# A change to a kernel

A Trainium2 kernel in Tile. Each change is traced through the code before it is run; then its result is given, and at the end why.

## The kernel

This version passes the check below. Parts that the changes do not touch are left out, as marked.

~~~python
from contextlib import ExitStack
import concourse.bass as bass
import concourse.tile as tile
from concourse import mybir
from concourse.bass import ds
from concourse.masks import make_identity
from concourse._compat import with_exitstack
F32 = mybir.dt.float32
I32 = mybir.dt.int32
BF16 = mybir.dt.bfloat16
FP16 = mybir.dt.float16
F32R = mybir.dt.float32r
AF = mybir.ActivationFunctionType
ALU = mybir.AluOpType
AX = mybir.AxisListType
ENG = mybir.EngineType
P = 128
D = 64
L = 3
T = 4
CH = T * P
BIG = 1.0e30
M_INIT = -1.0e20
NONE = 1.0e6
EPS = 1e-5
W = 32
BITS = 5
FAR = 2.0**100
GS = 4
LB = 4
FB = 4
BW = 4
SL = 16
WINDOWS = 22
SLOTS = WINDOWS * SL
BINS = 25
KEYED = 12
PART = SLOTS - 2 * P
REST = P - PART
TURN = 4
GC = 16
ROWS = 8
STRIDE = W // 2
BACK = 8
PAIRS = (P // (2 * SL), WINDOWS // 2, WINDOWS // 2)
LEAD = 8
REACH = (392, 416, 456, CH)
def slot(j):
    return j % 2 * (LB // 2) + j // 2
# ... lines 50 to 69 left out
):
    nc = tc.nc
    N = out.shape[0]
    NB = x.shape[0] // P
    NC = dst.shape[0]
    GS = 4
    groups = [(g, min(GS, NB - g)) for g in range(0, NB, GS)]
    J = -(-NC * NB // P)
    const = ctx.enter_context(tc.tile_pool(name="const", bufs=1))
    dram = ctx.enter_context(tc.tile_pool(name="dram", bufs=1, space=bass.MemoryType.DRAM))
    state = ctx.enter_context(tc.tile_pool(name="state", bufs=1))
    psum = ctx.enter_context(tc.tile_pool(name="psum", bufs=2, space=bass.MemoryType.PSUM))
    def ps(tag):
        return psum.tile([P, 512], F32, tag=tag, name=f"ps_{tag}")
    ident = const.tile([P, P], F32, name="ident")
    make_identity(nc, ident)
    wcat = const.tile([D, L, 3 * D], F32, name="wcat")
    bcat = const.tile([P, L, 3 * D], F32, name="bcat")
# ... lines 88 to 91 left out
    wq = const.tile([D, L, D], F32, name="wq")
    nc.sync.dma_start(wq, Wq.rearrange("l i o -> i l o"))
    bqT = const.tile([D, L], F32, name="bqT")
    with nc.allow_non_contiguous_dma(reason="three columns"):
        nc.scalar.dma_start(bqT, bq.rearrange("l o -> o l"))
    we = const.tile([D, L, D], F32, name="we")
    nc.sync.dma_start(we, We.rearrange("l i o -> i l o"))
    ev = const.tile([P, L, D], F32, name="ev")
    nc.sync.dma_start(ev[D:P], We.rearrange("l i o -> i l o"))
    eq = const.tile([D, L, P], F32, name="eq")
# ... lines 102 to 107 left out
    gb = const.tile([P, L - 1, 2, D], F32, name="gb")
    nc.scalar.dma_start(gb[:, :, 0, :], gamma.partition_broadcast(P))
    nc.scalar.dma_start(gb[:, :, 1, :], beta.partition_broadcast(P))
    eps = const.tile([P, 1], F32, name="eps")
    nc.vector.memset(eps, EPS)
    src_sb = const.tile([P, NC * T], I32, name="src_sb")
    nc.scalar.dma_start(src_sb, src)
    y = state.tile([P, NB, D], F32, name="y")
    nc.sync.dma_start(y, x.rearrange("(b p) d -> p b d", p=P))
    sk = state.tile([P, NB, D], F32, name="sk")
    qq = state.tile([P, NB * P], F32, name="qq")
    acc = state.tile([P, NB * P], F32, name="acc")
    meta = state.tile([P, NB, 3], F32, name="meta")
    pairs = dram.tile([P * J, 2], I32, name="pairs")
    n_pairs = const.tile([1, 1], I32, name="n_pairs")
    with tc.tile_pool(name="plan", bufs=1) as plan:
        NK = -(-NC // P)
        rows = plan.tile([P, NK, CH], I32, name="rows")
        first = plan.tile([P, NK], F32, name="first")
        last = plan.tile([P, NK], F32, name="last")
# ... lines 128 to 135 left out
        base = plan.tile([P, NB], F32, name="base")
        nc.gpsimd.iota(base, pattern=[[P, NB]], base=0, channel_multiplier=0, allow_small_or_imprecise_dtypes=True)
        chunk = plan.tile([P, NK], F32, name="chunk")
        nc.gpsimd.iota(chunk, pattern=[[P, NK]], base=0, channel_multiplier=1, allow_small_or_imprecise_dtypes=True)
        c_lo = plan.tile([P, NK], F32, name="c_lo")
        nc.vector.tensor_scalar(c_lo, chunk, -NONE, None, ALU.add)
        c_hi = plan.tile([P, NK], F32, name="c_hi")
        nc.vector.tensor_scalar(c_hi, chunk, 1.0, None, ALU.add)
        p_lo, p_hi = ps("a"), ps("s")
        for k in range(NK):
            has = plan.tile([P, NB], F32, tag="has", bufs=2, name="has")
            nc.vector.tensor_scalar(has, base, first[:, k : k + 1], None, ALU.is_gt)
            nc.vector.scalar_tensor_tensor(has, base, last[:, k : k + 1], has, ALU.is_le, ALU.mult)
            for col, p in ((c_lo, p_lo), (c_hi, p_hi)):
                m = plan.tile([P, NB], F32, tag="m", bufs=4, name="m")
                nc.vector.tensor_scalar(m, has, col[:, k : k + 1], None, ALU.mult)
                nc.tensor.transpose(p[:NB, k * P : (k + 1) * P], m, ident)
        span = plan.tile([NB, 3], F32, name="span")
# ... lines 154 to 158 left out
        ones = plan.tile([NB, P], F32, name="ones")
        nc.vector.memset(ones, 1.0)
        spread = plan.tile([NB, 2, P], F32, name="spread")
        nc.vector.tensor_scalar(spread[:, 0, :], ones, span[:, 0:1], None, ALU.mult)
        nc.vector.tensor_scalar(spread[:, 1, :], ones, span[:, 2:3], None, ALU.mult)
        upto = plan.tile([NB, NB], F32, name="upto")
# ... lines 165 to 171 left out
        end = plan.tile([P, NB], F32, name="end")
        nc.vector.tensor_copy(end, p_end[:, :NB])
        shift = plan.tile([P, NB], F32, name="shift")
        nc.vector.tensor_copy(shift, p_first[:, :NB])
        step = plan.tile([P, NB], F32, name="step")
# ... lines 177 to 179 left out
        pair = plan.tile([P, J], F32, name="pair")
        nc.gpsimd.iota(pair, pattern=[[1, J]], base=0, channel_multiplier=J, allow_small_or_imprecise_dtypes=True)
        of_b = plan.tile([P, J], F32, name="of_b")
        nc.vector.memset(of_b, 0.0)
        of_c = plan.tile([P, J], F32, name="of_c")
        nc.vector.tensor_scalar(of_c, pair, shift[:, 0:1], None, ALU.add)
        for b in range(NB - 1):
            past = plan.tile([P, J], F32, tag="past", bufs=2, name="past")
# ... lines 188 to 190 left out
        both = plan.tile([P, J, 2], I32, name="both")
# ... lines 192 to 204 left out
    def norm(pool, t, i):
        stat = pool.tile([P, NB], F32, tag="stat", name="stat", bufs=2)
        sq = pool.tile([P, NB, D], F32, tag="sq", name="sq", bufs=1)
# ... lines 208 to 211 left out
        var = pool.tile([P, NB], F32, tag="stat", name="var", bufs=2)
# ... lines 213 to 219 left out
    for layer in range(L):
        table = dram.tile([NB * P, 2 * D], F32, name=f"table{layer}")
        with tc.tile_pool(name=f"node{layer}", bufs=2) as work:
            for g, n in groups:
# ... lines 224 to 226 left out
                xT = work.tile([D, GS * P], F32, name="xT")
# ... lines 228 to 230 left out
                qT = work.tile([D, GS * P], F32, name="qT")
# ... lines 232 to 235 left out
                kv = work.tile([P, GS, 2 * D], F32, name="kv")
# ... lines 237 to 254 left out
        with tc.tile_pool(name=f"ahead{layer}", bufs=1) as ahead, tc.tile_pool(name=f"edge{layer}", bufs=2) as work:
# ... lines 256 to 277 left out
            def attend(pipe, iv, loaded):
# ... lines 279 to 286 left out
                cur = work.tile([P, 3], F32, name="cur", bufs=3)
                nc.vector.tensor_copy(cur, meta[:, ds(b, 1), :])
                q = work.tile([P, P], F32, name="q", bufs=3)
# ... lines 290 to 293 left out
                featT = work.tile([P, CH], F32, name="featT")
# ... lines 295 to 297 left out
                score = work.tile([P, CH], F32, name="score")
                nc.vector.tensor_scalar(score, to, cur[:, 0:1], -BIG, ALU.not_equal, ALU.mult)
                new = work.tile([P, 2], F32, name="new", bufs=3)
# ... lines 301 to 310 left out
                neg = work.tile([P, 1], F32, name="neg", bufs=3)
                nc.vector.tensor_scalar(neg, new[:, 0:1], -1.0, None, ALU.mult)
                keep = work.tile([P, 1], F32, name="keep", bufs=3)
                nc.scalar.activation(keep, cur[:, 1:2], AF.Exp, bias=neg)
                total_p = work.tile([P, 1], F32, name="total_p", bufs=3)
                prob = work.tile([P, CH], F32, name="prob")
# ... lines 317 to 320 left out
                probT = work.tile([P, CH], F32, name="probT")
# ... lines 322 to 334 left out
        with tc.tile_pool(name=f"post{layer}", bufs=2) as work:
            inv = work.tile([P, NB], F32, name="inv", bufs=1)
            nc.vector.tensor_scalar(inv, meta[:, :, 2], 1.0e-30, None, ALU.max)
            nc.vector.reciprocal(inv, inv)
            for g, n in groups:
                w = work.tile([P, GS, P], F32, name="w")
# ... lines 341 to 349 left out
                wT = work.tile([P, GS * P], F32, name="wT")
# ... lines 351 to 365 left out
    with tc.tile_pool(name="end", bufs=1) as work:
        x0 = work.tile([P, NB, D], F32, name="x0")
        nc.sync.dma_start(x0, x.rearrange("(b p) d -> p b d", p=P))
        top = work.tile([P, NB], F32, name="top")
        nc.vector.tensor_reduce(top, y, AX.X, ALU.max)
        nc.vector.tensor_tensor(y, y, top.unsqueeze(2).to_broadcast([P, NB, D]), ALU.subtract)
        ex = work.tile([P, NB, D], F32, name="ex")
        nc.scalar.activation(ex, y, AF.Exp)
        lse = work.tile([P, NB], F32, name="lse")
# ... lines 375 to 404 left out
):
    nc = tc.nc
    N = out.shape[0]
    NB = x.shape[0] // P
    NC = dst.shape[0]
    NK = -(-NC // P)
    R = P + 2
    end = max(0, NB - 2)
    groups = [(g, min(GS, end - g)) for g in range(0, end, GS)] + [(end, NB - end)]
    done = []
    for g, n in groups:
        f = min(1.0, (g + n) * P / N)
        slack = 1.0 + 6.0 * (NC * CH * f * (1.0 - f)) ** 0.5 / CH
# ... lines 418 to 425 left out
    const = ctx.enter_context(tc.tile_pool(name="const", bufs=1))
    dram = ctx.enter_context(tc.tile_pool(name="dram", bufs=1, space=bass.MemoryType.DRAM))
    state = ctx.enter_context(tc.tile_pool(name="state", bufs=1))
    psum = ctx.enter_context(tc.tile_pool(name="psum", bufs=2, space=bass.MemoryType.PSUM))
    inputs = ctx.enter_context(tc.tile_pool(name="inputs", bufs=1))
    picks = ctx.enter_context(tc.tile_pool(name="picks", bufs=3))
    feats = ctx.enter_context(tc.tile_pool(name="feats", bufs=FB))
    turns = ctx.enter_context(tc.tile_pool(name="turns", bufs=1))
    ahead = ctx.enter_context(tc.tile_pool(name="ahead", bufs=3))
    work = ctx.enter_context(tc.tile_pool(name="work", bufs=2))
    small = ctx.enter_context(tc.tile_pool(name="small", bufs=3))
    gates = ctx.enter_context(tc.tile_pool(name="gates", bufs=8 * LB))
    nodes = ctx.enter_context(tc.tile_pool(name="nodes", bufs=2))
    first_layer = ctx.enter_context(ExitStack())
    sorts = first_layer.enter_context(tc.tile_pool(name="sorts", bufs=2))
    def ps(tag):
        return psum.tile([P, 512], F32, tag=tag, name=f"ps_{tag}", bufs={"a": 2, "x": 2}.get(tag, 1))
    NT = NC // LB
    U0 = LEAD
    assert 2 * (WINDOWS - 1) + BW < NB <= 2 * BINS and NT % TURN == 0 and U0 % TURN == 0 and REST * LB == P
    EARLY = -(-(2 * (2 * PAIRS[0] - 1) + BW) // GS) * GS
    rows_now = inputs.tile([P, NB, D], F32, name="rows_now")
    halves = {0: inputs.tile([P, EARLY, 2, D], F32R, name="halves")}
    start = turns.tile([P, NK * CH], F32, name="start")
    def placed(layer, k):
        return k < NT and (layer > 0 or k >= U0)
    eaS = dram.tile([NC, D, CH], F32, name="eaS")
    eaP = dram.tile([NT, P, LB * T * D], F32, name="eaP")
    toS = dram.tile([NT, P, CH], BF16, name="toS")
    keyS = dram.tile([KEYED, NT // TURN + 1, TURN, LB, 2 * SL], FP16, name="keyS")
    xts = [x] + [dram.tile([NB * P, D], F32, name=f"x{i}") for i in range(1, L)]
    HEAD = U0 * LB * T
    src_a = const.tile([P, HEAD], I32, name="src_a")
    nc.sync.dma_start(src_a, src[:, :HEAD])
    src_b = const.tile([P, NC * T], I32, name="src_b")
    loaded, spares = {}, {}
    def fetch(layer, k):
        c0, m = batches[k]
        feat = feats.tile([P, LB * T * 2 * D], F32, name="feat")
        if placed(layer, k):
            nc.sync.dma_start(feat[:, LB * T * D :], eaP[k])
        if layer or placed(layer, k):
            feat = feat.rearrange("p (h c t d) -> p c t h d", h=2, c=LB, d=D)
        else:
# ... lines 470 to 476 left out
        if layer and placed(layer, k):
            spares[layer, k] = later.tile([P, D], F32, name="few", bufs=FB + 1)
    def rows_wanted(layer, k):
        m = batches[k][1]
        if not placed(layer, k):
            return [(c, t) for c in range(m) for t in range(T)]
        if not layer:
            return [(c, t) for c in range(m) for t in range(1, T)]
        return [(None, 0)] + [(c, T - 1) for c in range(m)]
    def indices(layer, k, c, t):
        if not placed(layer, k):
            return (src_a if not layer and k < U0 else src_b), k * LB * T + c * T + t
        return src_b, k * LB * T + (LB - 1 if c is None else t * LB + c)
    def take(layer, k, c, t, index):
        nc.gpsimd.indirect_dma_start(
            out=spares[layer, k] if c is None else loaded[layer, k][:, c, t, 0],
            out_offset=None,
            in_=xts[layer][:, :],
            in_offset=bass.IndirectOffsetOnAxis(ap=index, axis=0),
        )
    def gather_all(layer, k):
        for c, t in rows_wanted(layer, k):
            index, i = indices(layer, k, c, t)
            take(layer, k, c, t, index[:, i : i + 1])
    def settle(layer, k):
        if layer and placed(layer, k):
            for c in range(LB):
                nc.scalar.copy(
                    loaded[layer, k][PART:, c, 2, 0], spares[layer, k][c * REST : (c + 1) * REST, :]
                )
    pending = []
    def await_turn(layer, k):
        those = rows_wanted(layer, k)
        pending.extend((layer, k, c, t, k * LB + i * LB / len(those)) for i, (c, t) in enumerate(those))
    def release(layer, upto, copy=nc.vector.tensor_copy):
        while pending and pending[0][0] == layer and pending[0][4] < upto - 0.01:
            layer, k, c, t, _ = pending.pop(0)
            index, i = indices(layer, k, c, t)
            gate = gates.tile([P, 1], I32, name="gate")
            copy(gate, index[:, i : i + 1])
            take(layer, k, c, t, gate)
    ident = const.tile([P, P], F32, name="ident")
    make_identity(nc, ident)
    count = const.tile([P, 1], F32, name="count")
    nc.gpsimd.iota(count, pattern=[[0, 1]], base=0, channel_multiplier=1, allow_small_or_imprecise_dtypes=True)
    spot = const.tile([P, T], F32, name="spot")
    nc.gpsimd.iota(spot, pattern=[[P, T]], base=SLOTS, channel_multiplier=1, allow_small_or_imprecise_dtypes=True)
    ruler = const.tile([P, CH], FP16, name="ruler")
    nc.gpsimd.iota(ruler, pattern=[[1, CH]], base=0, channel_multiplier=0, allow_small_or_imprecise_dtypes=True)
    rank = const.tile([P, BW], F32, name="rank")
    nc.gpsimd.iota(rank, pattern=[[P, BW]], base=0, channel_multiplier=1, allow_small_or_imprecise_dtypes=True)
    slab = const.tile([P, BINS + 1], FP16, name="slab")
# ... lines 529 to 541 left out
    bqT = const.tile([D, L], F32, name="bqT")
    bkT = const.tile([D, L], F32, name="bkT")
# ... lines 544 to 546 left out
    ws = const.tile([D, L, D + 1], F32, name="ws")
    nc.scalar.dma_start(ws[:, :, :D], Ws.rearrange("l i o -> i l o"))
    sb = const.tile([P, L, D + 1], F32, name="sb")
    nc.scalar.dma_start(sb[:, :, :D], bs.partition_broadcast(P))
    def enter(g, n):
        y = rows_now[:, g : g + n]
        nc.sync.dma_start(y, x[g * P : (g + n) * P, :].rearrange("(j p) d -> p j d", p=P))
        return y
    def rows_of(g, n):
        y = nodes.tile([P, GS, D], F32, name="xr")[:, :n]
        nc.sync.dma_start(y, x[g * P : (g + n) * P, :].rearrange("(j p) d -> p j d", p=P))
        return y
    entered = {g: enter(g, n) for g, n in groups[:2]}
    fetch(0, 0)
    gather_all(0, 0)
    fetch(0, 1)
    await_turn(0, 1)
    spans = dram.tile([NK * P, 2], F32, name="spans")
    places = dram.tile([NC, BITS + 1, CH], BF16, name="places")
    base = const.tile([1, len(batches)], I32, name="base")
    spare_row = nodes.tile([P, 2, GS, R], F32, name="both", bufs=1).rearrange("p h j c -> p (h j c)")
    assert 5 * NC <= 4 * GS * R and NC <= GS * P
    ends = spare_row[0:1, : 2 * NC].rearrange("o (c two) -> o c two", two=2)
    span = const.tile([P, NK, 2], F32, name="span")
    low = const.tile([P, NK + 1], F32, name="low")
    tables = [dram.tile([(NB + 1) * P + BACK, R], F32, name=f"part{h}") for h in range(2)]
    empty = const.tile([P, R], F32, name="empty")
    qq = dram.tile([P, (NB + 1) * P + BACK], F32, name="qq")
    sk = state.tile([P, NB, D + 1], F32, name="sk")
    eps = const.tile([P, 1], F32, name="eps")
    def locate(k, m):
        half = CH // 2
        for i in range(2):
            at = slice(k * CH + i * half, k * CH + (i + 1) * half)
            room = nodes.tile([P, 2, GS, P], F32, name="w", bufs=1).rearrange("p h j c -> p (h j c)")
# ... lines 582 to 592 left out
    own = const.tile([P, 1], F32, name="own")
    nc.vector.tensor_copy(own, count)
    bit = const.tile([P, BITS + 1], F32, name="bit")
# ... lines 596 to 602 left out
    code = const.tile([P, P], F32, name="code")
# ... lines 604 to 611 left out
    codeT = const.tile([P, P], BF16, name="codeT")
    nc.vector.tensor_scalar(codeT, pc[:, :P], FAR, None, ALU.mult)
    tos = [const.tile([P, CH], BF16, name=f"to{i}") for i in range(2)]
# ... lines 615 to 631 left out
    fours = sorts.tile([P, 2 * T * D], F32, name="eN", bufs=1)
# ... lines 633 to 641 left out
    def mask_out(k):
        n = min(P, NC - k * P)
        nc.vector.tensor_scalar(
            start[:n, k * CH : (k + 1) * CH], rows[k][:n], float(N), low[:n, k : k + 1], ALU.min, ALU.subtract
        )
    eq = const.tile([D, L, P], F32, name="eq")
    be = const.tile([P, L], F32, name="be")
    def widen(i):
# ... lines 650 to 652 left out
        room = sorts.tile([P, 2 * T * D], F32, name="eN", bufs=1)
# ... lines 654 to 671 left out
    def judge():
# ... lines 673 to 675 left out
        odd = nodes.tile([P, GS * P], F32, name="wT", bufs=1)[0:1].bitcast(BF16)[:, : 2 * NC]
# ... lines 677 to 679 left out
        nc.vector.memset(limit, 0.0)
        for (g, n), c in zip(groups, done):
            if c < NC:
                nc.vector.memset(limit[:, c:], float((g + n) * P))
# ... lines 684 to 686 left out
        nc.vector.memset(limit, float((GS - 1) * P))
        for k in range(2, len(groups) + 1):
            nodes_ready = (groups[k][0] - 1) * P if k < len(groups) else NB * P
            nc.vector.memset(limit[:, LB * k :], float(nodes_ready))
            yield
# ... lines 692 to 707 left out
    ve = const.tile([P, L, D], F32, name="ve")
    bvb = const.tile([P, L, D], F32, name="bvb")
    gb = const.tile([P, L - 1, 2, D], F32, name="gb")
    ROW_ONE, ROW_P, ROW_H, ROW_B = BITS, BITS + 1, BITS + 2, BITS + 3
    assert NT * LB <= NC and U0 >= 1
    NG = -(-NT * LB // GC)
    few = const.tile([P, 2, NG], F32, name="few")
    fewest = const.tile([1, 2, NG], F32, name="fewest")
    worst = const.tile([1, 1], F32, name="worst")
    needs = const.tile([P, T], F32, name="needs")
    same = const.tile([P, P], BF16, name="same")
    shift = const.tile([P, BINS], FP16, name="shift")
    carry = sorts.tile([P, GC, BINS], FP16, name="carry", bufs=1)
    climb = sorts.tile([P, GC, BINS], FP16, name="climb", bufs=1)
    tri = const.tile([P, P], BF16, name="tri")
    ones = const.tile([P, P], BF16, name="ones")
    keyc = const.tile([P, LB], BF16, name="keyc")
    pickc = const.tile([P, LB], BF16, name="pickc")
    twice = const.tile([P, D], F32R, name="twice")
    kept = {0: const.tile([P, TURN * LB, P], F32R, name="kept0")}
    stamps = [const.tile([P, LB * T, W], BF16, name=f"stamp{i}") for i in range(2)]
# ... lines 729 to 742 left out
        at = [ident[:, i::W] for i in range(ROW_B + 1)]
# ... lines 744 to 749 left out
    def mark(g):
# ... lines 751 to 753 left out
        S = src_b[:, c0 * T : (c0 + m) * T]
        misc = sorts.tile([P, ROWS, GC * T], BF16, name="misc")[:, :, : m * T]
        pos = sorts.tile([P, GC * T], F32, name="pos")[:, : m * T]
        spare = sorts.tile([P, 5, GC * T], F32, name="spare", bufs=1)[:, :, : m * T]
        kinds = sorts.tile([P, T, BINS + 1, GC], FP16, name="kinds", bufs=1)[:, :, :, :m]
        counts = sorts.tile([P, 2, GC * BINS], FP16, name="bins", bufs=1)[:, :, : m * BINS]
        by = "p (c t) -> p c t"
# ... lines 761 to 809 left out
        nc.vector.tensor_scalar(flags, pc.rearrange(by, t=T), float(SL), None, ALU.is_lt)
# ... lines 811 to 818 left out
        at = pc.rearrange(by, t=T)
# ... lines 820 to 825 left out
        nc.vector.tensor_tensor(v.rearrange(by, t=T), at, needs.unsqueeze(1).to_broadcast([P, m, T]), ALU.subtract)
# ... lines 827 to 831 left out
        nc.vector.tensor_tensor(own.rearrange(by, t=T), own.rearrange(by, t=T), flags, ALU.mult)
# ... lines 833 to 859 left out
    class Move:
        def __init__(self, k, n):
            self.k, self.c0 = k, k * LB
            self.raw, self.rest, self.eT = [None, None], [None, None], [None, None]
            self.stamp = stamps[n % 2]
            self.hits = {}
        def load(self, i):
            self.raw[i] = sorts.tile([P, 2 * T * D], F32, name="raw", bufs=4)
            nc.sync.dma_start(
                self.raw[i].rearrange("p (c d) -> p c d", d=D),
                ea[self.c0 + 2 * i : self.c0 + 2 * i + 2].rearrange("c (t p) d -> p (c t) d", p=P),
            )
        def part(self, i, n):
            words = self.rest[i] if n else self.raw[i]
            return words.bitcast(BF16).rearrange("p (e two) -> p e two", two=2)[:, :, 0 if n == 2 else 1]
        def prepare(self, t, i):
            if t == 1:
                self.rest[i] = sorts.tile([P, 2 * T * D], F32, name="rest", bufs=4)
# ... lines 878 to 888 left out
        def row(self, s, i):
            t = T - 1 - s
            for c in range(2 * i, 2 * i + 2):
                hit = sorts.tile([P, REACH[t]], BF16, name=f"hit{t}", bufs=LB)
                at = self.at + c * T + t
                nc.vector.tensor_scalar(hit, ruler[:, : REACH[t]], self.pos[:, at : at + 1], None, ALU.is_equal)
                self.hits[t, c] = hit
        def products(self, ts):
            if ts[0] == T - 1:
                self.px = [ps("x") for _ in range(2)]
            for t in ts:
                for i in range(2):
                    for part in range(3):
                        for j in range(2):
                            nc.tensor.matmul(
                                self.px[i][j * D : (j + 1) * D, : REACH[t]],
                                self.part(i, part)[:, (j * T + t) * D : (j * T + t + 1) * D],
                                self.hits[t, 2 * i + j],
                                start=(t == T - 1 and part == 0),
                                stop=(t == 0 and part == 2),
                            )
        def codes(self, ts):
            if ts[0] == T - 1:
                self.pm = ps("m")
            for t in ts:
                for c in range(LB):
                    nc.tensor.matmul(
                        self.pm[c * W : (c + 1) * W, : REACH[t]],
                        self.stamp[:, c * T + t, :],
                        self.hits[t, c],
                        start=(t == T - 1),
                        stop=(t == 0),
                    )
        def drain(self):
            self.to = sorts.tile([P, CH], BF16, name="to", bufs=1)
            nc.scalar.copy(self.to, self.pm)
            for i in range(2):
                self.eT[i] = sorts.tile([P, CH], F32, name="eT")
                nc.scalar.copy(self.eT[i], self.px[i])
            nc.scalar.dma_start(toS[self.k], self.to)
            for i in range(2):
                c = self.c0 + 2 * i
                nc.scalar.dma_start(eaS[c : c + 2].rearrange("c d e -> (c d) e"), self.eT[i])
        def across(self, i):
            pn = ps("ma"[i])
            for t in range(T):
                nc.tensor.transpose(pn[:, t * P : (t + 1) * P], self.eT[i][:, t * P : (t + 1) * P], ident)
            eN = sorts.tile([P, 2 * T * D], F32, name="eN", bufs=1)
            nc.scalar.copy(
                eN.rearrange("p (j t d) -> p t j d", j=2, d=D), pn.rearrange("p (t j d) -> p t j d", j=2, d=D)
            )
            nc.scalar.dma_start(eaP[self.k, :, 2 * i * T * D : 2 * (i + 1) * T * D], eN)
        def index(self):
# ... lines 942 to 957 left out
            key = small.tile([LB, KEYED, 2 * SL], FP16, name="key", bufs=1)
# ... lines 959 to 967 left out
    def sorter():
# ... lines 969 to 971 left out
        for move in moves:
            g = move.c0 // GC
            if not marked or marked[-1][0] != g:
                marked.append((g, move))
        halves = [(t, i) for t in range(T) for i in range(2)]
# ... lines 977 to 990 left out
        for n, move in enumerate(moves):
            after = moves[n + 1] if n + 1 < len(moves) else None
            if not n or moves[n - 1].c0 // GC != move.c0 // GC:
                for _ in marking:
                    pass
# ... lines 996 to 1021 left out
            if after:
                for t, i in halves[4:6]:
                    after.prepare(t, i)
                    if n + 2 < len(moves):
                        moves[n + 2].load(i)
            move.drain()
# ... lines 1028 to 1035 left out
        last = small.tile([1, 1], F32, name="least")
# ... lines 1037 to 1041 left out
    def split(layer, g, n):
        y = rows_now[:, g : g + n]
        those = halves[g >= EARLY][:, g - EARLY * (g >= EARLY) :][:, :n]
        nc.scalar.copy(those[:, :, 0], y)
        nc.vector.tensor_tensor(those[:, :, 1], y, those[:, :, 0], ALU.subtract)
        for b in range(g, g + n):
            halved[b] = layer
    def opening():
        those = [(g, n) for g, n in groups if g < EARLY]
        for g, n in those:
            if g not in entered:
                entered[g] = enter(g, n)
        yield
        for g, n in those:
            split(0, g, n)
            yield
    def halve(layer, most):
        for g, n in groups:
            if most and g < 2 * (WINDOWS - 1) + BW and halved.get(g, 0) < layer < L and (layer - 1, g) in written:
                split(layer, g, n)
                most -= 1
    class Picker:
        def __init__(self, layer):
            self.layer = layer
            low = 0 if layer else U0
            self.jobs = []
            for k in range(low - TURN + 1, NT):
                for q in range(PAIRS[layer]):
                    if q % TURN == k % TURN:
                        self.jobs.append((k, max(k, low), min(k + TURN, NT), q))
            self.loads, self.aims = list(self.jobs), list(self.jobs)
            self.keys, self.hots = {}, {}
            self.aimed = 0
        def load(self):
            while self.loads and len(self.keys) < (7 if self.layer else 3):
                _, k0, k1, q = job = self.loads[0]
                if not self.layer and not coded.issuperset(range(k0, k1)):
                    return
                shape = [P, TURN * LB * 2 * SL]
                if self.layer:
                    key = later.tile(shape, FP16, name="key", bufs=7)
                else:
                    key = picks.tile(shape, FP16, name="key", bufs=3)
# ... lines 1085 to 1091 left out
        def span(self, job):
            _, k0, k1, _ = job
            return (0, TURN * LB) if k1 - k0 == TURN else (k0 % TURN * LB, ((k1 - 1) % TURN + 1) * LB)
        def aim(self):
            self.load()
            if not self.aims or self.aims[0] not in self.keys or len(self.hots) > (self.layer > 0):
                return
            job = self.aims.pop(0)
            a, b = self.span(job)
            pool = later if self.layer and self.aimed % 2 else picks
            self.aimed += 1
            made = []
            for h in range(BW):
                hot = pool.tile([P, TURN * LB, 2, SL], F32R, name="hot", bufs=BW)
# ... lines 1106 to 1116 left out
        def due(self, k):
            return bool(self.jobs) and self.jobs[0][0] <= k
        def ready(self, k):
            q = self.jobs[0][3] if self.due(k) else None
            return q is not None and all(halved.get(4 * q + h) == self.layer for h in range(2 + BW))
        def bank(self, k, tag="x"):
            if not self.due(k):
                return
            job = self.jobs[0]
            if job not in self.hots:
                self.aim()
            self.jobs.pop(0)
            made = self.hots.pop(job)
            q = job[3]
            a, b = self.span(job)
            px = ps(tag).rearrange("p (w k e) -> p w k e", w=2, e=SL)
            for w in range(2):
                for h in range(BW):
                    block = 2 * (2 * q + w) + h
                    assert halved[block] == self.layer
                    nc.tensor.matmul(
                        px[:, w, a:b],
                        halves[block >= EARLY][:, block - EARLY * (block >= EARLY)].rearrange("p h d -> p (h d)"),
                        made[h][:, a:b, w],
                        start=(h == 0),
                        stop=(h == BW - 1),
                    )
            t, at = q // TURN, q % TURN * 2 * SL
            nc.scalar.copy(
                kept[t][:, a:b, at : at + 2 * SL].rearrange("p k (w e) -> p w k e", w=2), px[:, :, a:b]
            )
            if self.layer:
                self.aim()
        def naturals(self, k, tags):
# ... lines 1151 to 1153 left out
            for ts, tag in (((0, 1), tags[0]), ((2,), tags[1])) if self.layer else (((0,), tags[0]),):
                n = P if ts[0] < 2 else PART
                pn = ps(tag)[:n, : len(ts) * LB * D].rearrange("p (t c d) -> p t c d", t=len(ts), d=D)
                for t in ts:
                    for c in range(LB):
# ... lines 1159 to 1161 left out
                those = found[:n, :, ts[0] : ts[-1] + 1, 0]
                if len(ts) > 1:
                    nc.vector.tensor_copy(those.rearrange("p c t d -> p t c d"), pn)
                else:
                    nc.vector.tensor_copy(those[:, :, 0], pn[:, 0])
    def late():
        for g, n in groups + [(NB, 1)]:
            for h in range(2):
                nc.scalar.dma_start(
# ... lines 1171 to 1186 left out
    def project(layer, g, n, y):
        pt = ps("a")
        for j in range(n):
            nc.tensor.transpose(pt[:D, j * P : (j + 1) * P], y[:, j, :], ident)
        xT = nodes.tile([D, GS * P], F32, name="xT", bufs=1)
        nc.vector.tensor_copy(xT[:, : n * P], pt[:D, : n * P])
        yield
        pe = ps("a")
        nc.tensor.matmul(pe[:, : n * P], eq[:, layer, :], xT[:, : n * P], start=True, stop=True)
        qs = nodes.tile([P, GS * P], F32, name="qs", bufs=1)
        nc.scalar.activation(qs[:, : n * P], pe[:, : n * P], AF.Identity, bias=be[:, layer : layer + 1])
        nc.sync.dma_start(qq[:, BACK + g * P : BACK + (g + n) * P], qs[:, : n * P])
        yield
        pk = ps("g")[:, : n * (D + 1)].rearrange("p (j c) -> p j c", j=n)
        for j in range(n):
            nc.tensor.matmul(pk[:, j, :], xT[:, j * P : (j + 1) * P], ws[:, layer, :], start=True, stop=True)
        nc.vector.tensor_tensor(
            sk[:, g : g + n, :], pk, sb[:, layer : layer + 1, :].to_broadcast([P, n, D + 1]), ALU.add
        )
    def begin(g, n):
        y = entered.get(g)
        if y is None:
            y = entered[g] = enter(g, n)
            yield
        yield from project(0, g, n, y)
    def norm(t, n, i, more=False):
        stat = small.tile([P, GS, nc.vector.BN_STATS_DIM], F32, name="stat")
        mv = small.tile([P, GS, nc.vector.BN_AGGR_DIM], F32, name="mv")
# ... lines 1215 to 1218 left out
        dev = small.tile([P, GS], F32, name="dev")[:, :n]
# ... lines 1220 to 1231 left out
    def finish(layer, g, n):
        at_end = g + n == NB
        both = nodes.tile([P, 2, GS, R], F32, name="both", bufs=1)
        for h in range(2):
# ... lines 1236 to 1240 left out
        yield
        if not at_end and g + 2 * GS > NB:
            for _ in range(3):
                yield
        mm = small.tile([P, 2, GS], F32, name="mm")[:, :, :n]
        qb = sk[:, g : g + n, D].unsqueeze(1).to_broadcast([P, 2, n])
        nc.vector.tensor_tensor(mm, qb, both[:, :, :n, P], ALU.subtract)
        top = small.tile([P, GS], F32, name="top")[:, :n]
        nc.vector.tensor_tensor(top, mm[:, 0], mm[:, 1], ALU.max)
        nc.vector.tensor_tensor(mm, mm, top.unsqueeze(1).to_broadcast([P, 2, n]), ALU.subtract)
        nc.scalar.activation(mm, mm, AF.Exp)
        if at_end and layer < L - 1:
            nc.scalar.preload_act_table(AF.Sqrt)
        yield
        w = nodes.tile([P, 2, GS, P], F32, name="w", bufs=1)
# ... lines 1256 to 1263 left out
        wT = nodes.tile([P, GS * P], F32, name="wT", bufs=1)
        nc.scalar.copy(wT[:, : n * P], pt[:, : n * P])
        el = small.tile([P, 2, GS], F32, name="el")[:, :, :n]
        nc.vector.tensor_tensor(el, mm, both[:, :, :n, P + 1], ALU.mult)
        inv = small.tile([P, GS], F32, name="inv")
        has = small.tile([P, GS], F32, name="has")[:, :n]
# ... lines 1270 to 1273 left out
        vb = nodes.tile([P, GS, D], F32, name="vb", bufs=1)[:, :n]
# ... lines 1275 to 1291 left out
        if layer < L - 1:
            yield from norm(y, n, layer, not at_end and g + 2 * GS > NB)
            nc.sync.dma_start(
                xts[layer + 1][g * P : (g + n) * P, :].rearrange("(j p) d -> p j d", p=P), y
            )
            written.add((layer, g))
            yield
            yield from project(layer + 1, g, n, y)
            return
        top = small.tile([P, GS], F32, name="high")[:, :n]
        nc.vector.tensor_reduce(top, y, AX.X, ALU.max)
        nc.vector.tensor_tensor(y, y, top.unsqueeze(2).to_broadcast([P, n, D]), ALU.subtract)
        ex = nodes.tile([P, GS, D], F32, name="ex", bufs=1)[:, :n]
        nc.scalar.activation(ex, y, AF.Exp)
        if at_end:
            nc.scalar.preload_act_table(AF.Ln)
        nc.vector.tensor_tensor(y, y, xr, ALU.add)
        yield
        lse = small.tile([P, GS], F32, name="lse")
        nc.vector.tensor_reduce(lse[:, :n], ex, AX.X, ALU.add)
        nc.scalar.activation(lse[:, :n], lse[:, :n], AF.Ln)
        if at_end:
            nc.scalar.preload_act_table(AF.Sqrt)
        yield
        for j in range(n):
            nc.vector.tensor_scalar(y[:, j, :], y[:, j, :], lse[:, j : j + 1], None, ALU.subtract)
        yield from norm(y, n, None, not at_end and g + 2 * GS > NB)
        full = min(n, N // P - g)
        if full:
            nc.sync.dma_start(out[g * P : (g + full) * P, :].rearrange("(j p) d -> p j d", p=P), y[:, :full])
        if full < n:
            nc.sync.dma_start(out[(g + full) * P :, :], y[: N - (g + full) * P, full, :])
    active = []
    ending = []
    written = set()
    def advance(those=None):
        those = active if those is None else those
        for g in list(those):
            if next(g, those) is those:
                those.remove(g)
    class Unit:
        def __init__(self, layer, c, m):
            self.layer, self.c, self.m = layer, c, m
            self.rows = P if m > 1 else W
            self.q = ahead.tile([P, (LB - 1) * STRIDE + W], F32, name="q")
            self.k = c // LB
            self.placed = placed(layer, self.k)
            self.plain = not layer and not self.placed
            self.to = tos[unit_of[c][0] % 2]
            n = BITS + 1
# ... lines 1342 to 1346 left out
        def ask(self):
            k = self.c // LB
            b = nc.values_load(
                base[0:1, k : k + 1],
                engines=(ENG.SP,),
                min_val=0,
                max_val=NB * P,
                skip_runtime_bounds_check_because="the least of a batch's nodes, NB*128 at most",
            )
            self.b = b + STRIDE * (self.c % LB)
            n = (self.m - 1) * STRIDE + W
            nc.sync.dma_start(self.q[:, :n], qq[:, ds(self.b, n)])
        def feat(self, j):
            c = self.c + j
            return loaded[self.layer, c // LB][:, c % LB]
        def across(self):
            self.featT = work.tile([P, LB, CH], F32, name="featT")
            if not self.plain:
                self.turned(True)
        def turned(self, back):
            kept = eaS[self.c : self.c + self.m].rearrange("c d e -> d c e")
            here = self.featT[D:, : self.m, :]
            if back:
                nc.sync.dma_start(here, kept)
            else:
                nc.sync.dma_start(kept, here)
        def turn(self, i, after=lambda: None):
            js = range(2 * i, min(2 * i + 2, self.m))
            if self.plain:
# ... lines 1376 to 1383 left out
                return
            n = len(js)
            pt = ps("a")[:, : n * CH // 2].rearrange("p (j t e) -> p j t e", j=n, e=P)
            for j in js:
# ... lines 1388 to 1394 left out
        def scores(self, bank):
            n = self.rows
            self.p_s = ps(bank)
            quarters = [slice(slot(j) * W, (slot(j) + 1) * W) for j in range(n // W)]
            for j, rows in enumerate(quarters):
                nc.tensor.matmul(self.p_s[rows], codeT[:, rows], self.to, start=True, stop=(j >= self.m))
            for j, rows in enumerate(quarters[: self.m]):
                nc.tensor.matmul(
                    self.p_s[rows], self.q[:, j * STRIDE : j * STRIDE + W], self.featT[:, j, :], start=False, stop=True
                )
            if self.plain and self.k >= NT:
                self.turned(False)
            self.part = work.tile([P, R], F32, name="part", bufs=4)
            top = small.tile([P, 1], F32, name="most")
# ... lines 1409 to 1411 left out
        def exps(self):
            n = self.rows
            self.prob = work.tile([P, CH], F32, name="prob", bufs=1)
            nc.scalar.activation(
                self.prob[:n],
                self.p_s[:n],
                AF.Exp,
                bias=self.part[:n, P : P + 1],
                accum_out=self.part[:n, P + 1 : P + 2],
            )
        def weights(self):
            n = self.rows
            p_t = ps("p").rearrange("p (t n) -> p t n", t=T)
            for t in range(T):
                nc.tensor.transpose(p_t[:, t, :n], self.prob[:n, t * P : (t + 1) * P], ident[:n, :n])
            self.probT = work.tile([P, T, P], F32, name="probT", bufs=1)
            copy = nc.vector.tensor_copy if self.layer else nc.scalar.copy
            copy(self.probT[:, :, :n], p_t[:, :, :n])
# ... lines 1430 to 1445 left out
        def store(self):
            for h in range(min(2, self.m)):
                n = (self.m - h + 1) // 2 * W
                at = slot(h) * W
                nc.sync.dma_start(
                    tables[(self.c + h) % 2][ds(self.b + STRIDE * h, n), :], self.part[at : at + n, :]
                )
    widen(0)
    first = begin(*groups[0])
    next(first)
    mask_out(0)
# ... lines 1457 to 1468 left out
    release(0, 2 * LB)
    active.append(begin(*groups[1]))
    active.append(late())
    active.append(opening())
    active.append(judge())
    advance()
    sorting = sorter()
    waiting = [begin(g, n) for g, n in groups[2:]]
    chunks = {}
    NU = len(units)
    CLOSE = NU - 5
    def ask(layer, u):
        if u < NU:
            chunks[layer, u] = Unit(layer, *units[u])
            chunks[layer, u].ask()
    rooms = [(0, k) for k in range(2, FB)]
    def serve():
        while rooms:
            layer, k = rooms[0]
            if k < len(batches):
                if not layer and placed(0, k) and k not in moved:
                    return
                fetch(layer, k)
                await_turn(layer, k)
            elif layer + 1 < L and k - len(batches) < FB:
                if not layer and k - len(batches) not in moved:
                    return
                fetch(layer + 1, k - len(batches))
            rooms.pop(0)
    def room(layer, k):
        rooms.append((layer, k))
        serve()
    def move(n):
        for _ in range(n):
            next(sorting, None)
            serve()
    class Line:
        def __init__(self, layer):
            self.layer = layer
            self.todo = list(zip(done, groups))
            self.scored = self.weighed = self.summed = self.stored = 0
        def sums(self, to):
            for u in range(self.summed, to):
                chunks[self.layer, u].sums()
                if units[u][1] == LB or u == NU - 1:
                    room(self.layer, u + FB if units[u][1] == LB else len(batches) - 1 + FB)
                self.summed = u + 1
        def weights(self, to):
            for u in range(self.weighed, to):
                chunks[self.layer, u].weights()
                self.weighed = u + 1
        def scores(self, to, bank="s", exps=True):
            for u in range(self.scored, to):
                chunks[self.layer, u].scores(bank)
                if exps:
                    chunks[self.layer, u].exps()
                self.scored = u + 1
        def store(self):
            for u in range(self.stored, self.summed):
                chunks[self.layer, u].store()
                self.stored = u + 1
            ended = sum(units[self.stored - 1]) if self.stored else 0
            while self.todo and self.todo[0][0] <= ended:
                ending.append(finish(self.layer, *self.todo.pop(0)[1]))
    def step(n=1):
        for _ in range(n):
            advance()
    def close_up(n=1):
        step(n)
        for _ in range(n):
            advance(ending)
    ask(0, 0)
    chunks[0, 0].across()
    serve()
    for layer in range(L):
        line = Line(layer)
        def free(u, j):
            lead = 2 * LB if not layer else min(2 * LB, LB + u)
            release(layer, u * LB + j + 1 + lead, nc.scalar.copy)
        def drip(u, n=1):
            points[0] += n
            lead = 2 * LB if not layer else min(2 * LB, LB + u)
            most = LB * (T - 1) if not layer else LB + 1
            release(layer, u * LB + min(points[0], most) * LB / most + lead, nc.scalar.copy)
        if not layer:
            picker = Picker(layer)
        for u in range(NU - 3):
            close = u >= CLOSE
# ... lines 1557 to 1559 left out
            if waiting:
                active.append(waiting.pop(0))
            if layer:
                close_up()
                line.scores(u)
                drip(u)
                picker.naturals(u + 1, "mg")
                picker.bank(u + 2)
                close_up(3) if close else step()
                this.turn(0, lambda: drip(u, 0.5))
# ... lines 1570 to 1574 left out
                close_up(3) if close else step()
                while picker.due(u + 2):
                    picker.bank(u + 2)
                drip(u)
                picker.load()
                line.sums(u)
                free(u, LB - 1)
                settle(layer, u + 1)
                picker.aim()
                continue
            paces = ((6, 4, 2, 2), (2,) * 4)[u] if u < 2 else (1,) * 4
# ... lines 1586 to 1594 left out
            line.scores(u, exps=False)
            picker.naturals(u + 1, "p")
            picker.bank(u + 2, "g")
            drip(u)
            ask(layer, u + 1)
# ... lines 1600 to 1607 left out
            drip(u)
            picker.load()
            move(paces[3])
            free(u, LB - 1)
            picker.aim()
        more = layer + 1 < L
        for _ in sorting:
            pass
        serve()
        if not layer:
            first_layer.close()
            later = ctx.enter_context(tc.tile_pool(name="later", bufs=1))
            halves[1] = later.tile([P, NB - EARLY, 2, D], F32R, name="halves1")
            kept[1] = later.tile([P, TURN * LB, P], F32R, name="kept1")
            kept[2] = later.tile([P, TURN * LB, PART], F32R, name="kept2")
        assert not picker.jobs
        if more:
            picker = Picker(layer + 1)
            picker.aim()
        def early(n=1):
            halve(layer + 1, n)
            if more and picker.ready(0):
                picker.bank(0, "s")
        u = NU - 3
        line.weights(u - 1)
# ... lines 1633 to 1642 left out
        line.weights(u)
        early(3)
        close_up()
        full.turn(1)
# ... lines 1647 to 1649 left out
        line.scores(u + 1, "x")
        early(3)
        ask(layer, u + 2)
        last = chunks[layer, u + 2]
# ... lines 1654 to 1657 left out
        rest.turn(0)
        early(2)
        line.weights(u + 1)
        close_up()
        line.scores(u + 2, "x")
        early()
        line.sums(u + 1)
        line.store()
        close_up()
        last.turn(0)
        early()
        line.weights(u + 2)
        line.scores(u + 3, "m")
        early()
        close_up()
        line.sums(u + 2)
        line.store()
        close_up()
        early()
        line.weights(u + 3)
        line.sums(u + 3)
        line.store()
        close_up()
        early()
        if more:
            ask(layer + 1, 0)
            chunks[layer + 1, 0].across()
        while active or len(ending) > 1:
            close_up()
            early()
        while ending and (not more or (layer, groups[-1][0]) not in written):
            close_up()
            early()
        if more:
            assert all((layer, g) in written for g, n in groups)
            for k in range(FB):
                if (layer + 1, k) not in loaded:
# ... lines 1695 to 1699 left out
            while ending:
                close_up()
            halve(layer + 1, len(groups))
            while picker.due(0):
                picker.bank(0)
            picker.naturals(0, "mg")
            settle(layer + 1, 0)
            while picker.due(1):
                picker.bank(1)
            picker.aim()
def kernel_body(tc: tile.TileContext, *args):
    nc = tc.nc
    with tc.tile_pool(name="flag", bufs=1) as pool:
        irregular = pool.tile([1, 1], I32, name="irregular")
        with tc.manual_schedule(engines={ENG.PE, ENG.DVE, ENG.Activation, ENG.SP, ENG.Pool}):
            main_path(tc, *args, irregular)
        flag = nc.values_load(irregular[0:1, 0:1], min_val=0, max_val=1, skip_runtime_bounds_check_because="a comparison")
        with tc.If(flag > 0):
            general_path(tc, *args)
_W = ["Wq", "bq", "Wk", "bk", "Wv", "bv", "We", "Ws", "bs", "ln_gamma", "ln_beta"]
def kernel(**inputs):
# ... lines 1721 to 1724 left out
    N, E = x.shape[0], src.shape[0]
    NP, NC = -(-N // P) * P, -(-E // CH)
    EP = NC * CH
# ... lines 1728 to 1739 left out
    args = [nc.dram_tensor(n, a.shape, mybir.dt.from_np(a.dtype), kind="ExternalInput").ap() for n, a in arrays.items()]
    args.append(nc.dram_tensor("out_0", (N, D), F32, kind="ExternalOutput").ap())
# ... lines 1742 to 1746 left out
~~~

## The check

Each version is built for the chip and then run in the instruction-level simulator with its race detector on. The run must end, and the outputs must be finite and agree with the reference within bounds. A version can fail by a data race, a semaphore race, a deadlock, NaN or inf, wrong values, a read of memory that it has not written, or a refusal by the build. The simulator fills memory that was never written with NaN and refuses most reads of bytes that still belong to an earlier tile. Tile gives a tile its slot at its first write; tiles of one tag take their slots in the order in which the code first writes them, while other ready work may be reordered; a deadlock over slots is found when the kernel is built.

## Change 1, to the kernel above

~~~diff
--- before.py
+++ after.py
@@ -1296,6 +1296,8 @@
             )
             written.add((layer, g))
             yield
+            while not at_end and len(ending) > 1 and g + 2 * GS > NB:
+                yield
             yield from project(layer + 1, g, n, y)
             return
         top = small.tile([P, GS], F32, name="high")[:, :n]
@@ -1682,12 +1684,10 @@
         if more:
             ask(layer + 1, 0)
             chunks[layer + 1, 0].across()
-        while active or len(ending) > 1:
+        while active:
             close_up()
-            early()
         while ending and (not more or (layer, groups[-1][0]) not in written):
             close_up()
-            early()
         if more:
             assert all((layer, g) in written for g, n in groups)
             for k in range(FB):
@@ -1698,6 +1698,9 @@
                 else:
                     gather_all(layer + 1, k)
             while ending:
+                halve(layer + 1, 1)
+                if picker.ready(0):
+                    picker.bank(0, "s")
                 close_up()
             halve(layer + 1, len(groups))
             while picker.due(0):
~~~

### Trace

1. Hunks in order.
 - `finish`: after `written.add((layer, g))` and its yield, a non-last group with `g + 2 * GS > NB` yields while `len(ending) > 1`. This delays `project`, and so its `xT`, `qs` (`nodes`, bufs=1), PSUM tags "a" and "g", and its writes to `qq` and `sk`.
 - Tail: `while active or len(ending) > 1` becomes `while active`, and both loops lose `early()`.
 - After the gathers, the `while ending` loop gains `halve(layer + 1, 1)` and a possible `picker.bank(0, "s")`, touching `halves`, `kept` and PSUM "s".

2. Which groups wait? The assert `2 * (WINDOWS - 1) + BW < NB <= 2 * BINS` gives 46 < NB <= 50. For NB=50, end=48 and the last groups are (40,4), (44,4), (48,2): 44+8=52>50 waits, 40+8=48 does not, and 48 is `at_end`. NB=49 gives (44,3), (47,2), and NB=48 gives (44,2), (46,2), each with one waiter. NB=47 gives (40,4), (44,1), (45,2), where 40 and 44 both qualify. Two waiters could hold each other in `ending`, and `while ending` would never finish. N is not printed. `BINS = 25` fits two blocks per bin at NB=49 or 50, so this stays a residual risk.

3. Does a single waiter end? With ending=[44, 48], each `advance(ending)` resumes 44, which sees length 2 and yields, then resumes 48. After its write, 48 goes through the yield and the two yields in `project(layer + 1, 48, 2, y)`, then `those.remove(g)` shortens the real list, because `those` is `ending`. The next round has length 1 and 44 enters `project`. The final `while ending` goes on until 44 is gone. If 48 has not yet been appended, length 1 lets 44 pass directly. Earlier groups do not wait and drain away. The wait closes.

4. Is `assert all((layer, g) in written ...)` still met? The second loop now stops once `(layer, 48)` is written. Group 44 adds itself to `written` before the new wait, so the wait cannot hide it. It must still get there before 48. Group 44 spends three additional yields, and `norm` gets a true fourth argument; its body is partly left out. `done` is also left out, so the head start cannot be counted exactly. `Line.store` appends in `todo` order, and several `close_up()` calls stand between the last stores. In the old version, equal positions would have put `project` of 44 and of 48 in step. The copy into 48's `xT` would then wait for 44's last `pk` matmul, while `pe` of 48 sits earlier on PE and reads the `xT` that this copy writes. That cycle would have failed the build, so equality is excluded. Group 44 ahead is the natural remaining case. Trailing by two or three rounds would trip the assert now. That is the chief doubt.

5. Does the new order overlap the single buffers? While 44 waits it holds only `y`, a slice of `rows_now`. Its `both`, `w`, `wT` and `vb` uses come before. `xT` and `qs` of 48 are written and read to the end before 44 takes its own. On "a", two banks rotate with readers issued in order. No slot cycle arises here.

6. Can a next-layer reader miss the late projection? `chunks[layer + 1, 0].ask()` reads `qq` before the loops, as it did before; unit 0's window is at the least nodes, and 44's columns start at BACK+5632. The other asks and the scores follow `while ending`, so `sk` and `qq` are written in program order before those reads. Writes of 44 and 48 go to disjoint columns.

7. Do the gathers read finished rows? `gather_all` reads `xts[layer + 1]` after every group's row DMA has been issued, given step 4. Tile adds the DMA semaphore wait on that DRAM tile. The delayed projection does not write `xts`.

8. Are the removed `early()` calls made good? `halve` splits only groups in `written`. The new loop handles some, and `halve(layer + 1, len(groups))` handles the rest before `while picker.due(0)`. `ready(0)` checks all six blocks of a pair, and `bank` asserts each one again. A job banked earlier is popped, so it is not repeated. For the last layer, `layer < L` is false with layer=L, and `more` is false, so removal changes nothing there.

9. Is "s" free? All scores of the layer have been consumed by `exps` before this loop, and `bank` issues its four-matmul groups and the ScalarE copy together. Each group ends with `stop=(h == BW - 1)`, so no accumulation is left open, and a later "s" tile waits for that copy. `halves` is fp32r in SBUF and `kept` is written from PSUM by ScalarE, both legal as before.

10. Weighing: the riskiest new access is the set of gathers from `xts[layer + 1]` while 44 is still unprojected, and it closes on `written.add` standing after the row DMA and before the wait. The open points are the unseen yield count against the assert, and NB=47. The likely case has one waiter ahead of the last group, so a pass is forecast.

Verdict before the run: it passes the check (chance of passing: 71 in 100).

### Result

The version passed the check.

## Why change 1 passed

A near version deadlocked:

~~~text
DeadlockException: Deadlock detected!
Tile xT_34951 (needed by I-34952, InstTensorCopy from kernel.py::1192) is waiting for a slot of tag 'xT' (without tag= or offset=, a tile's tag is its name) of pool 'nodes' (bufs=1); all of that tag's slots are held by xT_34946.
If the tiles on a line above must be live at the same time, raise bufs= for their tag or give some of them another tag.
  line 1744, in kernel: with tile.TileContext(nc) as tc:
~~~

From that version to this one:

~~~diff
--- before.py
+++ after.py
@@ -1297,5 +1297,5 @@
             written.add((layer, g))
             yield
-            while (layer, groups[-1][0]) not in written and g + 2 * GS > NB:
+            while not at_end and len(ending) > 1 and g + 2 * GS > NB:
                 yield
             yield from project(layer + 1, g, n, y)
@@ -1698,5 +1698,6 @@
                 else:
                     gather_all(layer + 1, k)
-            while ending or picker.ready(0):
+            while ending:
+                halve(layer + 1, 1)
                 if picker.ready(0):
                     picker.bank(0, "s")
~~~

The easiest break was `xT = nodes.tile([D, GS * P], F32, name="xT", bufs=1)`, now that a late group's `project` can meet the last group's. The near version held the late group only until the last was in `written`. `advance` resumes the earlier generator first, so in the next round both entered `project`.

The late group's `xT` took the slot, and the last group's `nc.vector.tensor_copy(xT...)` had to wait for the late group's `pk` matmuls. The code then issues both `pe` matmuls before those `pk` matmuls. On the in-order PE queue, the last group's `pe` waits for its own `xT` copy, and the `pk` that would free the slot stands behind it. The message names the `xT` tag, bufs=1 and an InstTensorCopy; the two groups are likely, since it does not name them.

`while not at_end and len(ending) > 1 and g + 2 * GS > NB:` makes the late group wait until the last generator has left `ending`, after its `pk` was issued. The last group is exempt through `not at_end`, so a single waiter gets released. The deciding rule comes from the code's issue order under `manual_schedule` plus the message's slot rule. The simulator pass settles nothing about the chip.

The trace in hindsight. The forecast was right. Steps 3 and 4 decided it: step 3 follows the last generator out of `ending`, and step 4 describes the cycle that equal positions create, which the near version's message bears out for tag `xT`. Step 4's "Group 44 ahead is the natural remaining case" was a guess resting on `done` and the left-out part of `norm`. The result settles that the assert on `written` held and that no pair of waiters held each other for ever in this run. It does not print NB, and it does not show that NB=47 would be safe: not run.

To carry over. When a generator is held back before taking a bufs=1 tile, check that its release comes after the other generator has issued the last reader of that tile, and not merely after an earlier milestone that lets both proceed in step.
